# A change to a kernel

A Trainium2 kernel in Tile for eight cores. Each change is traced through the code before it is run; then its result is given, and at the end why.

## The inputs

From the reference program:

~~~python
kernel_name = 'mk_adj_resnorm_d2_adj_r2_da5f37'
~~~

The reference program's inputs, by name, type and shape, before any split over the cores:

~~~text
x: bfloat16 [6144, 128]
adj: bfloat16 [6144, 6144]
L0_gnn_u: bfloat16 [6144, 2]
L0_gnn_W1: bfloat16 [128, 128]
L0_gnn_b1: bfloat16 [128]
L0_gnn_W2: bfloat16 [128, 128]
L0_gnn_b2: bfloat16 [128]
L0_gnn_Wg: bfloat16 [256, 128]
L0_gnn_bg: bfloat16 [128]
L0_gnn_Wn: bfloat16 [128, 2]
L0_gnn_bn: bfloat16 [2]
L0_gnn_g_in: bfloat16 [128]
L0_gnn_b_in: bfloat16 [128]
L0_gnn_g_out: bfloat16 [128]
L0_gnn_b_out: bfloat16 [128]
L1_gnn_weight: bfloat16 [128, 128]
L1_gnn_bias: bfloat16 [128]
~~~

## The kernel

This version passes the check below.

~~~python
import math
import concourse.bass as bass
from concourse import mybir
from concourse.masks import make_identity
from concourse.kernels.custom_comms.mesh import tile_mesh_allgather_device
F32 = mybir.dt.float32
BF = mybir.dt.bfloat16
ALU = mybir.AluOpType
ACT = mybir.ActivationFunctionType
N, D, P, NCORE = 6144, 128, 128, 8
NB = N // P
ROWS = N // NCORE
NJ = ROWS // P
GROUPS = [list(range(NCORE))]
MODES = "PPTTTT"
PIECE = 16
GRP = 8
LN_EPS = 1e-5
MAXN = 1.0 - 0.004
ZCLIP = 1.0 - 2.0 ** -23
ATMAX2 = 2.0 * 1.1334330
TINY = 1e-15
TINY2 = 1e-18
def input_shard_spec():
    rows = ("core_a", "core_b", "hbm")
    return {"adj": (rows, None), "x": (rows, None), "L0_gnn_u": (rows, None)}
def kernel(tc, ins, outs):
    nc = tc.nc
    v, s, g = nc.vector, nc.scalar, nc.gpsimd
    out = outs[0]
    x, adj = ins["x"], ins["adj"]
    def ts(o, i, s1, op0, s2=None, op1=None, eng=v):
        if op1 is None:
            eng.tensor_scalar(o, i, s1, None, op0)
        else:
            eng.tensor_scalar(o, i, s1, s2, op0, op1)
    with (
        tc.sbuf_pool(name="big", bufs=1) as big,
        tc.sbuf_pool(name="nat", bufs=2) as nat,
        tc.sbuf_pool(name="cst", bufs=1) as cst,
        tc.sbuf_pool(name="wk", bufs=4) as wk,
        tc.sbuf_pool(name="sm", bufs=8) as sm,
        tc.psum_pool(name="ps", bufs=1) as ps,
    ):
        s.preload_act_table_set("natural_log_exp_and_others")
        def load(name, shape, ap, eng, dt=BF):
            t = cst.tile(shape, dt, name=name)
            eng.dma_start(out=t[:], in_=ap)
            return t
        col = lambda nm: ins[nm][:].rearrange("(p o) -> p o", o=1)
        row = lambda nm: ins[nm][:].partition_broadcast(P)
        SP = {mybir.EngineType.SP}
        order_sp = tc.manual_schedule(engines=SP)
        order_sp.__enter__()
        xo = load("xo", [P, NJ, D], x.rearrange("(j p) d -> p j d", p=P), nc.sync)
        wn = load("wn", [P, 2], ins["L0_gnn_Wn"][:, :], s)
        gin = load("gin", [P, 1], col("L0_gnn_g_in"), nc.sync)
        bin_ = load("bin", [P, 1], col("L0_gnn_b_in"), s)
        ub = load("ub", [P, NJ, 2], ins["L0_gnn_u"].rearrange("(j p) c -> p j c", p=P), nc.sync)
        bnb = load("bnb", [P, 2], row("L0_gnn_bn"), s)
        gB = load("gB", [P, D], row("L0_gnn_g_in"), nc.sync)
        bB = load("bB", [P, D], row("L0_gnn_b_in"), s)
        aT = [big.tile([P, NB, 2 * P], BF, name=f"aT{c}") for c in range(NJ // 2)]
        aTj = [aT[j // 2][:, :, (j % 2) * P:(j % 2 + 1) * P] for j in range(NJ)]
        anat = {}
        def load_plain(j, pieces):
            if j not in anat:
                anat[j] = nat.tile([P, N], BF, name="anat")
            for q in pieces:
                c0, c1 = q * PIECE * P, (q + 1) * PIECE * P
                nc.sync.dma_start(out=anat[j][:, c0:c1], in_=adj[j * P:(j + 1) * P, c0:c1])
        load_plain(0, range(3))
        load_plain(1, range(1))
        w3 = load("w3", [P, D], ins["L1_gnn_weight"][:, :], nc.sync)
        goutb = load("goutb", [P, D], row("L0_gnn_g_out"), nc.sync)
        boutb = load("boutb", [P, D], row("L0_gnn_b_out"), nc.sync)
        hbias = load("hbias", [P, D], row("L1_gnn_bias"), nc.sync)
        hbcol = load("hbcol", [P, 1], col("L1_gnn_bias"), nc.sync)
        order_sp.__exit__(None, None, None)
        idb = cst.tile([P, P], BF, name="idb")
        make_identity(nc, idb[:])
        wtop = cst.tile([P, 2, D], BF, name="wtop")
        wbot = cst.tile([P, 3, D], BF, name="wbot")
        brow = cst.tile([1, 3, D], BF, name="brow")
        g.dma_start(out=wtop[:, 0, :], in_=ins["L0_gnn_Wg"][0:D, :])
        g.dma_start(out=wtop[:, 1, :], in_=ins["L0_gnn_W1"][:, :])
        g.dma_start(out=wbot[:, 0, :], in_=ins["L0_gnn_Wg"][D:2 * D, :])
        g.dma_start(out=wbot[:, 2, :], in_=ins["L0_gnn_W2"][:, :])
        for i, nm in enumerate(("L0_gnn_bg", "L0_gnn_b1", "L0_gnn_b2")):
            g.dma_start(out=brow[:, i, :], in_=ins[nm][:].unsqueeze(0))
        epst = cst.tile([P, 1], F32, name="epst")
        v.memset(epst[:], LN_EPS)
        tint = cst.tile([P, 1], F32, name="tint")
        v.memset(tint[:], TINY2)
        ones = cst.tile([P, P], F32, name="ones")
        v.memset(ones[:], 1.0)
        onr = cst.tile([1, P], BF, name="onr")
        v.memset(onr[:], 1.0)
        def rstd_(o, var):
            s.activation(o, var, ACT.Ln, bias=epst[:])
            s.activation(o, o, ACT.Exp, scale=-0.5)
        def tanh_of_exp(o):
            ts(o, o, 1.0, ALU.add)
            v.reciprocal(o, o)
            ts(o, o, -2.0, ALU.mult, 1.0, ALU.add)
        wdw = cst.tile([P, 3], F32, name="wdw")
        v.tensor_tensor(wdw[:, 2:3], wn[:, 1:2], wn[:, 0:1], ALU.subtract)
        v.tensor_tensor(wdw[:, 0:1], wdw[:, 2:3], gin[:], ALU.mult)
        v.tensor_tensor(wdw[:, 1:2], wdw[:, 2:3], bin_[:], ALU.mult)
        w3t = cst.tile([P, 4], BF, name="w3t")
        rem = cst.tile([P, 2], F32, name="rem")
        v.tensor_copy(w3t[:, 0:1], wdw[:, 0:1])
        v.tensor_tensor(rem[:, 0:1], wdw[:, 0:1], w3t[:, 0:1], ALU.subtract)
        v.tensor_copy(w3t[:, 1:2], rem[:, 0:1])
        v.tensor_tensor(rem[:, 1:2], rem[:, 0:1], w3t[:, 1:2], ALU.subtract)
        v.tensor_copy(w3t[:, 2:3], rem[:, 1:2])
        uf = cst.tile([P, NJ, 2], F32, name="uf")
        ts(uf[:], ub[:], 1e-10, ALU.max, 1.0, ALU.min)
        s.activation(uf[:], uf[:], ACT.Ln)
        ts(uf[:], uf[:], 0.0, ALU.min, -1.0, ALU.mult)
        ts(uf[:], uf[:], 1e-10, ALU.add)
        s.activation(uf[:], uf[:], ACT.Ln)
        order_pe = tc.manual_schedule(engines={mybir.EngineType.PE})
        order_pe.__enter__()
        pxt = ps.tile([P, GRP, P], BF, name="pt", bufs=2)
        for j in range(NJ):
            nc.tensor.transpose(pxt[:, j, :], xo[:, j, :], idb[:])
        xT = cst.tile([P, NJ, P], BF, name="xT")
        s.copy(xT[:], pxt[:, 0:NJ, :])
        pc = ps.tile([P, 512], F32, name="E3a")[:]
        nc.tensor.matmul(pc[:, 0:2], ones[:], wdw[:, 0:2], start=True, stop=True)
        pdot = ps.tile([P, 512], F32, name="E3b")[:]
        for j in range(NJ):
            for t in range(3):
                nc.tensor.matmul(pdot[:, j:j + 1], xT[:, j, :], w3t[:, t:t + 1],
                                 start=(t == 0 and j == 0), stop=(t == 2), skip_group_check=True)
        cc2 = cst.tile([P, 2], F32, name="cc2")
        bnd = cst.tile([P, 1], F32, name="bnd")
        v.tensor_tensor(bnd[:], bnb[:, 0:1], bnb[:, 1:2], ALU.subtract)
        ts(cc2[:], pc[:, 0:2], -1.0, ALU.mult)
        ngd = cst.tile([P, NJ], F32, name="ngd")
        v.tensor_tensor(ngd[:], uf[:, :, 1], uf[:, :, 0], ALU.subtract)
        ts(ngd[:], ngd[:], cc2[:, 1:2], ALU.add, bnd[:], ALU.add)
        st = cst.tile([P, NJ, 6], F32, name="st")
        mv0 = cst.tile([P, NJ, 2], F32, name="mv0")
        for j in range(NJ):
            v.bn_stats(st[:, j, :], xo[:, j, :])
        for j in range(NJ):
            v.bn_aggr(mv0[:, j, :], st[:, j, :])
        rr = cst.tile([P, NJ], F32, name="rr")
        t1 = cst.tile([P, NJ], F32, name="t1")
        gate = cst.tile([P, NJ], F32, name="gate")
        nmr = cst.tile([P, NJ], F32, name="nmr")
        rstd_(rr[:], mv0[:, :, 1])
        v.scalar_tensor_tensor(t1[:], mv0[:, :, 0], cc2[:, 0:1], pdot[:, 0:NJ], ALU.mult, ALU.add)
        v.scalar_tensor_tensor(nmr[:], mv0[:, :, 0], -1.0, rr[:], ALU.mult, ALU.mult)
        v.tensor_tensor(t1[:], t1[:], rr[:], ALU.mult)
        v.tensor_tensor(gate[:], t1[:], ngd[:], ALU.is_gt)
        xn = cst.tile([P, NJ, D], BF, name="xn")
        xg = cst.tile([P, NJ, D], BF, name="xg")
        gx = cst.tile([P, NJ, D], BF, name="gx")
        H = NJ // 2
        fl = lambda t: t[:].rearrange("p a d -> p (a d)")
        xga = [big.tile([P, NCORE, H, D], BF, name=f"xga{h}") for h in range(2)]
        bc = lambda t: t[:].unsqueeze(1).to_broadcast([P, H, D])
        block = tc.collective(replica_groups=GROUPS, shared_outs=[xga[0][:], xga[1][:]], sems=2)
        cc = block.__enter__()
        def gather(cc, sem, o, i):
            inc = cc.remote_dma_broadcast_einops(o, i, remote_sem=sem, repeat="R p f -> S p R f")
            cc.wait_inc(sem, inc, acquire=[o])
        for h in range(2):
            hs = slice(h * H, (h + 1) * H)
            for j in range(h * H, (h + 1) * H):
                if j % H == 2:
                    s.activation(xn[:, j, :], xo[:, j, :], ACT.Identity, scale=rr[:, j:j + 1], bias=nmr[:, j:j + 1])
                else:
                    ts(xn[:, j, :], xo[:, j, :], mv0[:, j, 0:1], ALU.subtract, rr[:, j:j + 1], ALU.mult)
            v.tensor_tensor(xn[:, hs, :], xn[:, hs, :], bc(gB), ALU.mult)
            v.tensor_tensor(xn[:, hs, :], xn[:, hs, :], bc(bB), ALU.add)
            for j in range(h * H, (h + 1) * H):
                if j % H == 2:
                    s.activation(xg[:, j, :], xn[:, j, :], ACT.Copy, scale=gate[:, j:j + 1])
                else:
                    ts(xg[:, j, :], xn[:, j, :], gate[:, j:j + 1], ALU.mult)
            gather(cc, cc.sems[h], xga[h][:].rearrange("p r j d -> p r (j d)"),
                   xg[:, hs, :].rearrange("p j d -> p (j d)"))
        block.__exit__(None, None, None)
        v.tensor_copy(anat[1][:, PIECE * P:PIECE * P + 1], xg[:, NJ - 1, 0:1])
        order_sp = tc.manual_schedule(engines=SP)
        order_sp.__enter__()
        load_plain(1, [1, 2])
        for j in range(2, NJ):
            if MODES[j] == "T":
                for b0, b1 in ([(0, NB // 2), (NB // 2, NB)] if j == NJ - 1 else [(0, NB)]):
                    nc.sync.dma_start_transpose(out=aTj[j][:, b0:b1, :], in_=adj[j * P:(j + 1) * P, b0 * P:b1 * P])
            else:
                load_plain(j, range(3))
        order_sp.__exit__(None, None, None)
        ncopy = [0]
        def ptrans(j, qs=range(NB // GRP), on=None):
            for q in qs:
                pt = ps.tile([P, GRP, P], BF, name=("pt", "S")[ncopy[0] % 4 // 2], bufs=2)
                for k in range(GRP):
                    b = q * GRP + k
                    nc.tensor.transpose(pt[:, k, :], anat[j][:, b * P:(b + 1) * P], idb[:])
                o = aTj[j][:, q * GRP:(q + 1) * GRP, :]
                if on is s or (on is None and ncopy[0] % 5 in (1, 3)):
                    s.copy(o, pt[:])
                else:
                    v.tensor_copy(o, pt[:])
                ncopy[0] += 1
        v.tensor_copy(gx[:], gate[:].unsqueeze(2).to_broadcast([P, NJ, D]))
        v1T = cst.tile([P, NJ, P], BF, name="v1T")
        gT = cst.tile([P, NJ, P], BF, name="gT")
        x1 = {}
        xta = [big.tile([P, NCORE, D], BF, name=f"xta{j}") for j in range(NJ)]
        oa = [big.tile([P, NCORE, 2, D], BF, name=f"oa{c}") for c in range(NJ // 2)]
        block = tc.collective(replica_groups=GROUPS, sems=2 * NJ,
                              shared_outs=[t[:] for t in xta] + [t[:] for t in oa])
        cc = block.__enter__()
        KO = [(h, R, j) for h in range(2) for R in range(NCORE) for j in range(H)]
        KR = [(h, R, j) for R in range(NCORE) for h in range(2) for j in range(H)]
        pVt = {}
        def aggregate(j, bs=range(NB)):
            if j not in pVt:
                pVt[j] = ps.tile([P, P], F32, name="S", bufs=2)[:] if j % 2 else ps.tile([P, P], F32, name="V")[:]
            for b in bs:
                h, R, jj = KO[b] if j < 1 else KR[b]
                nc.tensor.matmul(pVt[j], xga[h][:, R, jj, :], aTj[j][:, R * NJ + h * H + jj, :],
                                 start=(b == 0), stop=(b == NB - 1), skip_group_check=True)
        def op(eng, cost, dep=True, after=0.0):
            return ("op", eng, cost, dep, after)
        oD = lambda cost, dep=True: op("D", cost, dep)
        oA = lambda cost, dep=True: op("A", cost, dep)
        oE = lambda cost, dep=True, after=0.0: op("E", cost, dep, after)
        oG = lambda cost, dep=True: op("G", cost, dep)
        LAT = {"D": 0.13, "A": 0.14, "E": 0.12, "G": 0.13}
        MARK = {}
        def merge(strands, t0):
            free = dict.fromkeys(LAT, t0)
            live = []
            def spawn(gen, t, rank):
                th = {"g": gen, "ready": t, "prev": t, "rank": rank, "next": None}
                live.append(th)
                step(th)
            def step(th):
                th["next"] = next(th["g"], ("end",))
                settle(th)
            def settle(th):
                while True:
                    nx = th["next"]
                    if nx[0] == "wait":
                        if nx[1] not in MARK:
                            return
                        th["ready"] = max(th["ready"], MARK[nx[1]])
                        th["prev"] = max(th["prev"], MARK[nx[1]])
                    elif nx[0] == "set":
                        MARK[nx[1]] = th["ready"] + nx[2]
                    elif nx[0] == "spawn":
                        spawn(nx[1], th["ready"], th["rank"] + nx[2])
                    else:
                        return
                    th["next"] = next(th["g"], ("end",))
            for rank, gen in strands:
                spawn(gen, t0, rank)
            while live:
                for th in live:
                    settle(th)
                live[:] = [th for th in live if th["next"][0] != "end"]
                best = None
                for th in live:
                    if th["next"][0] != "op":
                        continue
                    _, eng, cost, dep, after = th["next"]
                    t = max(free[eng], th["ready"] if dep else th["prev"], after)
                    if best is None or (t, th["rank"]) < best[0]:
                        best = ((t, th["rank"]), th)
                if best is None:
                    assert not live, [th["next"] for th in live]
                    break
                (t, _), th = best
                _, eng, cost, dep, after = th["next"]
                free[eng] = t + cost
                if dep:
                    th["prev"] = t
                th["ready"] = max(th["ready"], t + cost + LAT[eng])
                step(th)
        tt = v.tensor_tensor
        stt = v.scalar_tensor_tensor
        act = s.activation
        mm = lambda o, l, r, **k: nc.tensor.matmul(o, l, r, skip_group_check=True, **k)
        def stats(t, n, mv):
            b6 = sm.tile([P, 2, 6], F32, name="b6")
            for k in range(n):
                yield oD(.2, k == 0)
                v.bn_stats(b6[:, k, :], t[:, k, :])
            for k in range(n):
                yield oD(.075, k == 0)
                v.bn_aggr(mv[:, k, :], b6[:, k, :])
        def transposed(j, qs, eng, due):
            for q in qs:
                pt = ps.tile([P, GRP, P], BF, name="pt" if eng is s else "S", bufs=2)
                yield oE(.53, False, due[q // 2])
                for k in range(GRP):
                    b = q * GRP + k
                    nc.tensor.transpose(pt[:, k, :], anat[j][:, b * P:(b + 1) * P], idb[:])
                o = aTj[j][:, q * GRP:(q + 1) * GRP, :]
                if eng is s:
                    yield oA(.904)
                    s.copy(o, pt[:])
                else:
                    yield oD(.598)
                    v.tensor_copy(o, pt[:])
                yield ("set", f"T{j}_{q}", 0)
        def mine():
            for src, dst in ((xn, v1T), (gx, gT)):
                pt = ps.tile([P, GRP, P], BF, name="pt", bufs=2)
                yield oE(.4, False)
                for j in range(NJ):
                    nc.tensor.transpose(pt[:, j, :], src[:, j, :], idb[:])
                yield oA(.69)
                s.copy(dst[:], pt[:, 0:NJ, :])
            yield ("set", "own", 0)
        def prepare():
            yield ("wait", "T1_4")
            yield oA(.293)
            act(junk[:], hbias[:], ACT.Square, accum_out=hc[:, 0:1])
            yield oA(.19)
            act(hc[:, 1:2], hc[:, 0:1], ACT.Ln, bias=tint[:])
            yield oA(.095)
            act(hc[:, 2:3], hc[:, 1:2], ACT.Exp, scale=0.5)
            yield oA(.095, False)
            act(hc[:, 3:4], hc[:, 1:2], ACT.Exp, scale=-0.5)
            yield oD(.07)
            ts(hc[:, 2:3], hc[:, 2:3], 40.0, ALU.min)
            yield oA(.095)
            act(hc[:, 2:3], hc[:, 2:3], ACT.Exp, scale=2.0)
            yield oD(.87, False)
            tt(xbo[:], xo[:], boutb[:].unsqueeze(1).to_broadcast([P, NJ, D]), ALU.add)
            yield oD(.07)
            ts(hc[:, 2:3], hc[:, 2:3], 1.0, ALU.add)
            yield oD(.08)
            v.reciprocal(hc[:, 2:3], hc[:, 2:3])
            yield oD(.07)
            ts(hc[:, 2:3], hc[:, 2:3], -2.0, ALU.mult, 1.0, ALU.add)
            yield oD(.07)
            stt(hc[:, 4:5], hc[:, 2:3], MAXN, hc[:, 3:4], ALU.min, ALU.mult)
            yield oD(.13)
            ts(hbc[:], hbcol[:], hc[:, 4:5], ALU.mult)
            yield oD(.2, False)
            ts(hb[:], hbias[:], hc[:, 4:5], ALU.mult)
            yield oD(.07, False)
            tt(hc[:, 5:6], hc[:, 4:5], hc[:, 4:5], ALU.mult)
            yield from weights()
            yield oD(.07)
            tt(hc[:, 5:6], hc[:, 5:6], hc[:, 0:1], ALU.mult)
            yield oD(.07)
            ts(hc[:, 6:7], y2, 1.0, ALU.add)
        def weights():
            pw = ps.tile([P, GRP, P], BF, name="pt", bufs=2)
            yield oE(.1)
            nc.tensor.transpose(pw[:, 0, :], w3[:], idb[:])
            yield oD(.14)
            v.tensor_copy(wx[:, 0:D], pw[:, 0, :])
            pv = ps.tile([P, 256], F32, name="pt", bufs=2)[:]
            yield oE(.05)
            mm(pv[:, 0:1], w3[:], hbc[:], start=True, stop=True)
            yield oD(.07)
            v.tensor_copy(wx[:, D:D + 1], pv[:, 0:1])
            yield oE(.1)
            mm(pv[:, 2:D + 3], negm[:], wx[:, 0:D + 1], start=True, stop=True)
            yield oD(.2)
            tt(wxc[:], wx[:, 0:D + 1], pv[:, 2:D + 3], ALU.add)
            yield ("set", "wx", 0)
        def chain(tiles, tags, go):
            n = len(tiles)
            j0 = tiles[0]
            ks = list(enumerate(tiles))
            W = lambda nm, dt=F32, **kw: wk.tile([P, n, D], dt, name=nm, **kw)[:]
            if go:
                yield ("wait", go)
            pE = []
            for k, j in ks:
                yield oE(.6)
                pE.append(ps.tile([P, 512], F32, name=tags[k])[:])
                mm(pE[k][:, 0:384], onr[:], fl(brow), start=True, stop=False)
                mm(pE[k][:, 0:256], v1T[:, j, :], fl(wtop), start=False, stop=False)
                mm(pE[k][:, 256:384], idb[:], xo[:, j, :], start=False, stop=False)
            yield ("wait", f"V{tiles[-1]}")
            v2T = W("v2T", BF)
            for k, j in ks:
                yield oD(.2, k == 0)
                tt(v2T[:, k, :], pVt[j], gT[:, j, :], ALU.mult)
            yield ("set", f"v2T{j0}", 0)
            for k, j in ks:
                yield oE(.2, k == 0)
                mm(pE[k][:, 0:384], v2T[:, k, :], fl(wbot), start=False, stop=True)
            e = W("e")
            for k, j in ks:
                yield oA(.16, k == 0)
                act(e[:, k, :], pE[k][:, 0:128], ACT.Exp, scale=-1.0)
            yield oD(.07 + .065 * n)
            ts(e, e, 1e18, ALU.min)
            yield oA(.1 + .1 * n)
            act(e, e, ACT.Ln, bias=1.0)
            yield oA(.1 + .1 * n)
            act(e, e, ACT.Exp, scale=-1.0)
            y = W("y")
            for k, j in ks:
                yield oD(.2, k == 0)
                tt(y[:, k, :], e[:, k, :], pE[k][:, 128:256], ALU.mult)
            for k, j in ks:
                yield oD(.2, k == 0)
                tt(y[:, k, :], y[:, k, :], pE[k][:, 256:384], ALU.add)
            yield ("set", f"y{j0}", 0)
            q = sm.tile([P, 32, 2], F32, name="q", bufs=6)
            c = lambda i: q[:, i, 0:n]
            mv = sm.tile([P, 2, 2], F32, name="mv")
            yield from stats(y, n, mv)
            yc = W("yc")
            z = W("z0", BF, bufs=6)
            yield oA(.19)
            act(c(0), mv[:, 0:n, 1], ACT.Ln, bias=epst[:])
            for k, j in ks:
                yield oD(.263, False)
                stt(yc[:, k, :], y[:, k, :], mv[:, k, 0:1], goutb[:], ALU.subtract, ALU.mult)
            yield oA(.095, n == 1)
            act(c(0), c(0), ACT.Exp, scale=-0.5)
            for k, j in ks:
                yield oD(.263, k == 0)
                stt(z[:, k, :], yc[:, k, :], q[:, 0, k:k + 1], xbo[:, j, :], ALU.mult, ALU.add)
            mz = sm.tile([P, 2, 2], F32, name="mz", bufs=6)
            def radius():
                yield from stats(z, n, mz)
                yield ("set", f"mz{j0}", 0)
                yield oA(.19)
                act(c(1), mz[:, 0:n, 1], ACT.Ln, bias=epst[:])
                yield oA(.19, False)
                act(c(2), mz[:, 0:n, 1], ACT.Ln, scale=float(D), bias=tint[:])
                yield ("set", f"l{j0}", 0)
                yield oA(.095)
                act(c(1), c(1), ACT.Exp, scale=-0.5)
                yield oA(.095, False)
                act(c(3), c(2), ACT.Exp, scale=0.5)
                if n == 1:
                    yield oD(.13)
                    ts(c(3), c(3), c(1), ALU.mult, ZCLIP, ALU.min)
                else:
                    yield oD(.07)
                    tt(c(3), c(3), c(1), ALU.mult)
                    yield oD(.07)
                    ts(c(3), c(3), ZCLIP, ALU.min)
                yield oA(.095)
                act(c(4), c(3), ACT.Ln, bias=1.0)
                yield oA(.095, False)
                act(c(3), c(3), ACT.Ln, scale=-1.0, bias=1.0)
                yield oD(.07)
                tt(c(4), c(3), c(4), ALU.subtract)
                yield ("set", f"u{j0}", 0)
                yield ("wait", "pool")
                x1b = W("x1b", BF, bufs=6)
                for k, j in ks:
                    yield oG(.763)
                    ts(x1b[:, k, :], z[:, k, :], mz[:, k, 0:1], ALU.subtract, q[:, 1, k:k + 1], ALU.mult, eng=g)
                for k, j in ks:
                    if j // 2 not in x1:
                        x1[j // 2] = ps.tile([P, 2, P], F32, name=("pt", "pt", "E3b")[j // 2], bufs=(2, 2, 1)[j // 2])
                    p0 = (j % 2) * (P // 2)
                    yield ("wait", "S0")
                    yield ("wait", "num4")
                    yield oE(.14)
                    for h in range(2):
                        mm(x1[j // 2][p0:p0 + P // 2, h, :], idb[:, h:P:2], x1b[:, k, :], start=True, stop=True)
                    yield ("set", f"x1_{j}", 0)
            yield ("spawn", radius(), .1)
            pt = ps.tile([P, GRP, P], BF, name="pt", bufs=2)
            for k, j in ks:
                yield oE(.07, k == 0)
                nc.tensor.transpose(pt[:, k, :], z[:, k, :], idb[:])
            zT = W("zT", BF)
            yield oA(.08 + .08 * n)
            s.copy(zT, pt[:, 0:n, :])
            yield ("wait", "wx")
            if n == 1:
                pM = [pE[0][:, 0:256]]
                pX = pM[0][:, D:D + 1]
            else:
                pM = ps.tile([P, 2, 256], F32, name="mx")
                pX = pM[:, :, D]
                pM = [pM[:, k, :] for k in range(n)]
            for k in range(n):
                yield oE(.1, k == 0)
                mm(pM[k][:, 0:D + 1], zT[:, k, :], wxc[:], start=True, stop=True)
            yield ("set", f"mx{j0}", 0)
            jk = W("jk")
            for k in range(n):
                yield oA(.25, k == 0)
                act(jk[:, k, :], pM[k][:, 0:D], ACT.Square, accum_out=q[:, 5, k:k + 1])
            yield oA(.19)
            act(c(6), c(5), ACT.Ln, bias=tint[:])
            yield ("wait", f"l{j0}")
            yield oD(.07)
            tt(c(5), c(6), c(2), ALU.subtract)
            yield oA(.095, False)
            act(c(6), c(6), ACT.Exp, scale=-0.5)
            yield oA(.095)
            act(c(5), c(5), ACT.Exp, scale=0.5)
            yield oD(.07, False)
            stt(c(8), c(6), 2.0, pX, ALU.mult, ALU.mult)
            yield ("wait", f"u{j0}")
            if n == 1:
                yield oA(.19)
                act(c(7), c(4), ACT.Exp, scale=c(5))
            else:
                yield oD(.07)
                tt(c(7), c(4), c(5), ALU.mult)
                yield oA(.095)
                act(c(7), c(7), ACT.Exp)
            yield oD(.07)
            ts(c(7), c(7), 0.5, ALU.mult, 0.5, ALU.add)
            yield oD(.08)
            v.reciprocal(c(7), c(7))
            yield oD(.07)
            ts(c(7), c(7), -1.0, ALU.add, MAXN, ALU.min)
            yield oD(.08)
            tt(q[:, 9:11, 0:n], q[:, 7:9, 0:n], q[:, 7:8, 0:n].to_broadcast([P, 2, n]), ALU.mult)
            yield oD(.13)
            stt(c(12), c(9), y2, c(10), ALU.add, ALU.add)
            yield oD(.13, False)
            stt(c(13), c(9), y2, c(10), ALU.mult, ALU.add)
            num = W("num")
            def numer():
                yield oD(.13)
                stt(c(18), c(10), y21, c(7), ALU.add, ALU.mult)
                yield oD(.07, False)
                ts(c(19), c(9), -1.0, ALU.mult, 1.0, ALU.add)
                yield oD(.07)
                tt(c(18), c(18), c(6), ALU.mult)
                yield oD(.08, False)
                v.reciprocal(c(20), c(19))
                yield oD(.07)
                tt(c(18), c(18), c(20), ALU.mult)
                for k in range(n):
                    yield oD(.263, k == 0)
                    stt(num[:, k, :], pM[k][:, 0:D], q[:, 18, k:k + 1], hb[:], ALU.mult, ALU.add)
                yield ("set", f"num{j0}", 0)
            yield ("spawn", numer(), .1)
            yield oD(.07)
            ts(c(12), c(12), 0.0, ALU.max)
            yield oD(.07, False)
            ts(c(13), c(13), 1.0, ALU.add, TINY, ALU.max)
            yield oA(.19)
            act(q[:, 14:16, 0:n], q[:, 12:14, 0:n], ACT.Ln, bias=tint[:])
            yield oD(.07)
            tt(c(16), c(14), c(15), ALU.subtract)
            yield oA(.095, False)
            act(c(21), c(19), ACT.Ln, scale=0.5)
            yield oA(.095)
            act(c(16), c(16), ACT.Exp, scale=0.5)
            yield oD(.07, False)
            tt(c(17), c(14), c(15), ALU.add)
            yield oD(.07, False)
            stt(c(17), c(17), -0.5, c(21), ALU.mult, ALU.add)
            yield oD(.07)
            ts(c(16), c(16), MAXN, ALU.min)
            yield oA(.095, False)
            act(c(17), c(17), ACT.Exp)
            yield oA(.095)
            act(c(22), c(16), ACT.Ln, bias=1.0)
            yield oA(.095, False)
            act(c(16), c(16), ACT.Ln, scale=-1.0, bias=1.0)
            yield oD(.07)
            tt(c(22), c(22), c(16), ALU.subtract)
            yield ("wait", f"num{j0}")
            xt = W("xt", BF)
            for k, j in ks:
                yield oD(.256, k == 0)
                ts(xt[:, k, :], num[:, k, :], q[:, 22, k:k + 1], ALU.mult, q[:, 17, k:k + 1], ALU.mult)
                gather(cc, cc.sems[j], xta[j][:], xt[:, k, :])
                yield ("set", f"xt{j}", 2.9)
                if j == 2:
                    yield ("set", "pool", .8)
                if j == NJ - 1:
                    yield ("set", "xs", 0)
        outv = out.rearrange("(r c p h) d -> c p r (h d)", c=NJ // 2, p=P, h=2)
        pS = {}
        def l1(i, j, Rs):
            pr, h = divmod(i, 2)
            if i not in pS:
                if pr == 1:
                    pS[i] = pS[h, "bank"][:, 1, :]
                elif pr == 0:
                    pS[h, "bank"] = ps.tile([P, 2, P], F32, name="S", bufs=2)
                    pS[i] = pS[h, "bank"][:, 0, :]
                elif h == 0:
                    pS[i] = ps.tile([P, P], F32, name="V")[:]
                else:
                    pS[i] = ps.tile([P, 512], F32, name="E3a")[:, 0:P]
            for R in Rs:
                mm(pS[i], aT[pr][:, R * NJ + j, h:2 * P:2], xta[j][:, R, :],
                   start=(j == 0 and R == 0 and pr != 1), stop=(j == NJ - 1 and R == NCORE - 1))
        def finish(tiles):
            n = len(tiles)
            ks = list(enumerate(tiles))
            yield ("wait", f"S{tiles[-1]}")
            q = sm.tile([P, 10, 2], F32, name="q1")
            c = lambda k: q[:, k, 0:n]
            R_ = wk.tile([P, 2, P], F32, name="R_", bufs=6)
            j1 = wk.tile([P, 2, P], F32, name="j1", bufs=6)
            j2 = wk.tile([P, 2, P], F32, name="j2", bufs=6)
            for k, i in ks:
                yield oA(.16, k == 0)
                act(R_[:, k, :], pS[i], ACT.Relu)
                yield oA(.25, False)
                act(j1[:, k, :], pS[i], ACT.Square, accum_out=q[:, 0, k:k + 1])
            for k, i in ks:
                yield oD(.202, False)
                stt(j2[:, k, :], R_[:, k, :], 1.0, R_[:, k, :], ALU.mult, ALU.mult, accum_out=q[:, 1, k:k + 1])
            yield oA(.19)
            act(q[:, 2:4, 0:n], q[:, 0:2, 0:n], ACT.Ln, bias=tint[:])
            yield oD(.07)
            stt(c(4), c(2), ATMAX2, c(3), ALU.max, ALU.subtract)
            yield oA(.095, False)
            act(c(6), c(3), ACT.Exp, scale=-0.5)
            yield oA(.095)
            act(c(5), c(4), ACT.Exp, scale=-0.5)
            yield oA(.095)
            act(c(5), c(5), ACT.Exp, scale=-2.0 * math.exp(0.5 * ATMAX2))
            yield oD(.07)
            ts(c(5), c(5), 0.5, ALU.mult, 0.5, ALU.add)
            yield oD(.08)
            v.reciprocal(c(5), c(5))
            yield oD(.07)
            ts(c(5), c(5), -1.0, ALU.add, MAXN, ALU.min)
            yield oD(.07)
            tt(c(5), c(5), c(6), ALU.mult)
            z = wk.tile([P, 2, D], F32, name="z", bufs=6)
            for k, i in ks:
                yield ("wait", f"x1_{i // 2 * 2}")
                yield ("wait", f"x1_{i // 2 * 2 + 1}")
                yield oD(.263, k == 0)
                stt(z[:, k, :], R_[:, k, :], q[:, 5, k:k + 1], x1[i // 2][:, i % 2, :], ALU.mult, ALU.add)
            mv = sm.tile([P, 2, 2], F32, name="mv1")
            yield from stats(z, n, mv)
            yield oA(.19)
            act(c(7), mv[:, 0:n, 1], ACT.Ln, bias=epst[:])
            yield oA(.095)
            act(c(7), c(7), ACT.Exp, scale=-0.5)
            o = wk.tile([P, 2, D], BF, name="o", bufs=6)
            for k, i in ks:
                pr, h = divmod(i, 2)
                yield oD(.256, k == 0) if tiles[0] != 0 else oG(.763, k == 0)
                ts(o[:, k, :], z[:, k, :], mv[:, k, 0:1], ALU.subtract, q[:, 7, k:k + 1], ALU.mult,
                   eng=v if tiles[0] != 0 else g)
                gather(cc, cc.sems[NJ + i], oa[pr][:, :, h, :], o[:, k, :])
                yield ("set", f"o{i}", 0)
                if h == 1:
                    nc.sync.dma_start(out=outv[pr], in_=oa[pr][:].rearrange("p r h d -> p r (h d)"))
        def spine():
            MARK["V0"] = 25.6
            for j, t in ((1, 0), (2, 33.37), (3, 38.77), (4, 44.42), (5, 47.37)):
                for b in range(0, NB, 4):
                    if MODES[j] == "P" and (j > 1 or b >= 2 * GRP):
                        yield ("wait", f"T{j}_{b // GRP}")
                    yield oE(.265, False, t if j < 5 or b < NB // 2 else 50.47)
                    aggregate(j, range(b, b + 4))
                yield ("set", f"V{j}", .1)
            order = [(i, j) for j in range(2) for i in range(4)] + [(i, j) for i in (4, 5) for j in range(2)]
            order += [(i, j) for j in (2, 3) for i in range(NJ)] + [(i, j) for i in range(NJ) for j in (4, 5)]
            for i, j in order:
                yield ("wait", f"xt{j}")
                if i >= 4:
                    yield ("wait", "v2T5" if i == 4 else "num3")
                for R in (0, 4):
                    yield oE(.265, False, 54.57)
                    l1(i, j, range(R, R + 4))
                if j == NJ - 1:
                    yield ("set", f"S{i}", .1)
                if j == 3:
                    yield ("set", "l1_3", 0)
        xbo = cst.tile([P, NJ, D], F32, name="xbo")
        junk = cst.tile([P, D], F32, name="junk")
        hc = cst.tile([P, 8], F32, name="hc")
        hb = cst.tile([P, D], F32, name="hb")
        y2, y21 = hc[:, 5:6], hc[:, 6:7]
        hbc = cst.tile([P, 1], BF, name="hbc")
        wx = cst.tile([P, 130], BF, name="wx")
        negm = cst.tile([P, P], BF, name="negm")
        v.memset(negm[:], -1.0 / P)
        wxc = cst.tile([P, D + 1], BF, name="wxc")
        ts(wbot[:, 1, :], wbot[:, 2, :], -1.0, ALU.mult)
        tt(brow[:, 1, :], brow[:, 1, :], brow[:, 2, :], ALU.subtract)
        order = tc.manual_schedule(engines={mybir.EngineType.DVE, mybir.EngineType.Activation})
        order.__enter__()
        ptrans(0)
        ptrans(1, range(0, 2))
        aggregate(0)
        C1 = (0, 28.0, 29.6)
        merge([(-1, transposed(1, (2, 4), s, C1)), (-1, transposed(1, (3, 5), v, C1)), (0, mine()), (1, prepare()),
               (0, chain([0], ("E3a",), "own")), (1, chain([1], ("E3b",), "own")), (2, chain([2], ("mx",), "own")),
               (3, chain([3], ("E3a",), "num0")), (4, chain([4], ("E3b",), "num1")), (5, chain([5], ("mx",), "num2")),
               *((6 + i, finish([i])) for i in range(NJ)), (10, spine())], 25.6)
        order.__exit__(None, None, None)
        order_pe.__exit__(None, None, None)
        block.__exit__(None, None, None)
~~~

## The check

Each version is built for the chip and then run in the instruction-level simulator with its race detector on. The run must end, and the outputs must be finite and agree with the reference within bounds. A version can fail by a data race, a semaphore race, a deadlock, NaN or inf, wrong values, a read of memory that it has not written, or a refusal by the build. The simulator fills memory that was never written with NaN and refuses most reads of bytes that still belong to an earlier tile. Tile gives a tile its slot at its first write; tiles of one tag take their slots in the order in which the code first writes them, while other ready work may be reordered; a deadlock over slots is found when the kernel is built.

## Change 1, to the kernel above

~~~diff
--- before.py
+++ after.py
@@ -665,19 +665,16 @@
                     yield oE(.265, False, t if j < 5 or b < NB // 2 else 50.47)
                     aggregate(j, range(b, b + 4))
                 yield ("set", f"V{j}", .1)
-            order = [(i, j) for j in range(2) for i in range(4)] + [(i, j) for i in (4, 5) for j in range(2)]
-            order += [(i, j) for j in (2, 3) for i in range(NJ)] + [(i, j) for i in range(NJ) for j in (4, 5)]
-            for i, j in order:
+        def layer1(i):
+            yield ("wait", (None, "v2T5", "first0", "first1", "v2T4", "num3")[i] or "V0")
+            for j in range(NJ):
                 yield ("wait", f"xt{j}")
-                if i >= 4:
-                    yield ("wait", "v2T5" if i == 4 else "num3")
                 for R in (0, 4):
                     yield oE(.265, False, 54.57)
                     l1(i, j, range(R, R + 4))
-                if j == NJ - 1:
-                    yield ("set", f"S{i}", .1)
-                if j == 3:
-                    yield ("set", "l1_3", 0)
+                    if i < 2 and j == 0 and R == 0:
+                        yield ("set", f"first{i}", 0)
+            yield ("set", f"S{i}", .1)
         xbo = cst.tile([P, NJ, D], F32, name="xbo")
         junk = cst.tile([P, D], F32, name="junk")
         hc = cst.tile([P, 8], F32, name="hc")
@@ -698,8 +695,9 @@
         C1 = (0, 28.0, 29.6)
         merge([(-1, transposed(1, (2, 4), s, C1)), (-1, transposed(1, (3, 5), v, C1)), (0, mine()), (1, prepare()),
                (0, chain([0], ("E3a",), "own")), (1, chain([1], ("E3b",), "own")), (2, chain([2], ("mx",), "own")),
-               (3, chain([3], ("E3a",), "num0")), (4, chain([4], ("E3b",), "num1")), (5, chain([5], ("mx",), "num2")),
-               *((6 + i, finish([i])) for i in range(NJ)), (10, spine())], 25.6)
+               (4, chain([3], ("E3a",), "num0")), (4, chain([4], ("E3b",), "num1")), (4, chain([5], ("mx",), "num2")),
+               *((6 + i, finish([i])) for i in range(NJ)), (10, spine()),
+               *((11 + i, layer1(i)) for i in range(NJ))], 25.6)
         order.__exit__(None, None, None)
         order_pe.__exit__(None, None, None)
         block.__exit__(None, None, None)
~~~

### Trace

1. The diff, hunk by hunk.
   - Hunk 1 removes the `order` list and the loop over it from `spine()`. It adds `layer1(i)`, six generators that each run `j` = 0..5 for one output tile. Touched: PSUM tags `S` (2 slots), `V` (1), `E3a` (1), the dictionary `pS`, and the marks `first0`, `first1`, `S{i}`. Mark `l1_3` disappears.
   - Hunk 2 changes the rank of chain 3 from 3 to 4 and of chain 5 from 5 to 4, and adds the six strands at ranks 11 to 16. No shape, semaphore or SBUF tile changes.

2. Do all waits have a setter? `l1_3` has no `("wait", "l1_3")` in the printed code, so its removal strands nobody. The new first waits are `V0` (i=0, through `None or "V0"`), `v2T5`, `first0`, `first1`, `v2T4`, `num3`. `MARK["V0"]` is set in `spine()`; `v2T{j0}` and `num{j0}` are set in each chain; `first{i}` is set for i = 0, 1 after R=0 of j=0. `S{i}` is set once per strand. The assertion `assert not live` finds no strand left waiting, because `first1` needs only `v2T5` and `xt0`, and chain 5 waits only on `num2`, `V5`, `wx` and its own marks before `xt5`.

3. Does the Python dictionary hold the bank when tiles 2 and 3 ask for it? For i=2, `divmod` gives pr=1, h=0, and `pS[0, "bank"][:, 1, :]` is read. `pS[0, "bank"]` is made in `l1(0, 0, range(0, 4))`, which runs after the `yield oE` and before `yield ("set", "first0", 0)`. Tile 3 pairs with `first1` in the same way. No missing key.

4. Do the accumulation bits survive the new interleaving? The flag is `start=(j == 0 and R == 0 and pr != 1)`. In bank 0 the only start is tile 0's first matmul; tile 2 never starts. The output spans 128 partitions, so that start clears the bits of the whole 2 KiB bank in all four quadrants, which is the zero region the Trainium skill's PSUM page describes. Tile 2's columns 128..255 then overwrite first and add afterwards. Tile 2 emits nothing before `first0`, and PE keeps emission order under `order_pe`. Had tile 2 run first, tile 0's start would have wiped its bits; `first0` excludes that. Bank 1 is the same with `first1`. Tiles 4 and 5 have banks of their own and start at j=0, R=0. Six j times eight R gives 48 products per tile, as before.

5. Slots of tag `S`. The last earlier users are `pVt[3]` and `pVt[5]`. Bank 0 needs one of them free. Could its first matmul stand on PE before the reader `tt(v2T[:, k, :], pVt[j], ...)` of tile 3 is emitted? Strand 0 first waits for `xt0`, set 2.9 after chain 0's last product, and its cost op carries `after` 54.57. Chain 3 starts at `num0`, which precedes `xt0`'s final product by a string of small ops, and `V3` falls near 38.77 + 12·0.265 = 41.95. Its remaining needs are one 0.6 PE op and one DVE op, so `v2T3` is emitted well before. `pVt[5]` is first written from 47.37, and its second half from 50.47 ends near 52.1, also before 54.57. Bank 1 now waits for `v2T5` explicitly, where the old loop leaned on time. Strand 0 has rank 11 and cannot be later than strand 1 at equal time, so bank 0 is written first.

6. Slots of `V` and `E3a`. Tile 4 takes `V` after `pVt[4]`; its last reader is chain 4's multiply, emitted before `v2T4` is set. The old guard `v2T5` was a different mark, but `v2T4` names the actual reader. Tile 5 takes `E3a` after chain 3, whose `pM` is `pE[0][:, 0:256]`; the last read is the `num` line, followed by `("set", "num3", 0)`, with `jk` and `pX` reads emitted earlier. Both close.

7. Tiles `x1`. Pairs 0 and 1 take both `pt` slots and keep them until `finish`. A later `pt` user would hang. Each x1 matmul waits for `S0`, and strand 0 reaches `S0` only after `xt0` through `xt5`; every chain's `pt` transpose and its `s.copy(zT, ...)` are emitted before its `xt`. `weights()` sets `wx` before any chain gets that far, so its `pt` tiles are past too. Pair 2 uses `E3b` after `num4`. No hang.

8. Reads and writes of one bank. After `S0`, `finish([0])` reads `pS[0]` on ScalarE while strand 2 may still write columns of the same bank. The skill says a bank × quadrant shared by two engines collides. The two views belong to one tile, and dependency tracking serializes same-bank pairs of different engines in emission order. As the emission order is a legal order for every engine, that adds no cycle.

9. Order of the outputs. `finish` with h=1 issues `nc.sync.dma_start(out=outv[pr], in_=oa[pr]...)`, which needs the h=0 gather emitted earlier. Could `S1` come before `S0`, or `finish(1)` overtake `finish(0)`? At each available `j` the strands compete with the same `xt` mark, and rank 11 beats 12, 13 beats 14, 15 beats 16. The differing first waits are over long before `xt5`: `v2T4` and `num3` are both met before then. So even strands end first, at least 0.53 ahead. `finish` strands run identical op sequences with ranks 6 + i, so the later one stays behind at each engine. `finish([0])` ends on `oG`, but GpSimd's six x1b ops depend on `u` and `pool`, and their last input precedes `xt5` and its 2.9 delay; the last op of `finish([0])` is not held past that of `finish([1])`. The shorter spacing of S marks does not invert a pair.

10. The rank change. Chains 3, 4 and 5 share rank 4, ties going to list order. Their starts are `num0`, `num1`, `num2` and their data `V3`, `V4`, `V5` fall several microseconds apart. Could three `pt` transposes be emitted before the first copy? That needs all three chains within about a microsecond at the same place; `V3` near 42, `V4` near 47.6 and `V5` near 52 keep them apart, though exact merged times are not computed here. Tag `num` has 4 slots: the fifth needs `xt0` emitted, long past when chain 4's numerator comes. Tags `q`, `mz`, `z0`, `x1b` have 6 slots for 6 chains.

11. Cross-core waits. Each `l1(i, j)` is emitted after `xt{j}`'s gather, and all cores run the same program. A PE wait on `xta[j]` depends only on instructions emitted earlier on every core, so the new order makes no cycle.

12. Weighing. No certain fault was found. The riskiest access is tile 2's unstarted accumulation in bank 0; it closes with `yield ("set", f"first{i}", 0)` after tile 0's start. The remaining risk is a slot cycle from shifted merge times, in `pt` or `S`, which would be a deadlock. The forecast is that the version passes.

Verdict before the run: it passes the check (chance of passing: 85 in 100).

### Result

The version read memory that it had not written, or went out of bounds.

~~~text
concourse.bass_interp.WorkerFailure: Worker process crashed during simulation: 1 (exit code 1), 2 (exit code 1), 3 (exit code 1), 4 (exit code 1), 5 (exit code 1), 6 (exit code 1), 7 (exit code 1), 8 (exit code 1)
Worker 1 raised RuntimeError: Attempt to read data for sbuf tensor q_952 (id: 113) accessed memory that's uninitialized
(The other workers' errors are in this exception's `raised`, and on stderr.)
~~~

## Trying a fix

The message names an unwritten read in `q_952`, a tile `q` of `chain`; which chain is not printed. Inside `q` only one cross-strand read of a value written after the spawn has no mark: the main strand emits `act(c(21), c(19), ACT.Ln, scale=0.5)`, while `c(19)` is written in spawned `numer()`. That strand ranks 0.1 lower and needs two turns on `D`; the reader waits for no mark. Formerly chain 3's numerator, 3.1, beat chain 4 at 4 and chain 5 at 5. The change makes all three chains rank 4 and their numerators 4.1, so on a busy engine other chains, and the main strand itself, likely pass the writer. Dependencies follow emission, so the reader gets unwritten bytes. A mark after the write, awaited before the read, holds at any rank. The output DMA relies likewise on its partner's emission; existing mark `o{i}` can guard it.

~~~diff
--- before.py
+++ after.py
@@ -535,4 +535,5 @@
                 yield oD(.07, False)
                 ts(c(19), c(9), -1.0, ALU.mult, 1.0, ALU.add)
+                yield ("set", f"den{j0}", 0)
                 yield oD(.07)
                 tt(c(18), c(18), c(6), ALU.mult)
@@ -554,4 +555,5 @@
             yield oD(.07)
             tt(c(16), c(14), c(15), ALU.subtract)
+            yield ("wait", f"den{j0}")
             yield oA(.095, False)
             act(c(21), c(19), ACT.Ln, scale=0.5)
@@ -656,4 +658,5 @@
                 yield ("set", f"o{i}", 0)
                 if h == 1:
+                    yield ("wait", f"o{i - 1}")
                     nc.sync.dma_start(out=outv[pr], in_=oa[pr][:].rearrange("p r h d -> p r (h d)"))
         def spine():
~~~

`den{j0}` places the write of `c(19)` before its reader in every chain. The numerator waits for no mark, so the main strand cannot be stranded; `o0`, `o2` and `o4` come from strands that do not wait for their partners. No tile or semaphore is added. Small shifts in merged times could still expose a slot cycle in `pt` or `S`, or a fault the crash hid, but the version was already built with nearly the same order, so passing is likely. Chance of passing: 84 in 100.

The patched version passed the check.

The run confirms the patched version, which was not run on a chip; it does not name the chain behind `q_952`. The patch cures the fault and keeps the new strands and ranks. `den{j0}` withholds merge orders that emit the read first. The `o{i - 1}` hunk was not tested alone and may be unneeded. `xbo`, read before `("wait", "wx")`, and `y2` and `y21`, written after `wx` is set, still rest on estimated times.

## Why change 1 failed

The merge emits each strand's instructions by simulated time and rank, and Tile draws dependencies from the order of emission: the code's `merge` and the message decide the case. Before the change, only estimated time and rank put the write of `c(19)` first. A chip would be harmed too: with the read emitted first, nothing makes it follow the write, so `c(17)` and then `xt` would be scaled from stale SBUF.

The trace in hindsight. Step 10 went wrong. It weighed the rank change only for tile slots, and kept chains 3 to 5 apart by the times of `V3`, `V4` and `V5`, with "exact merged times are not computed here". It did not list the cross-strand reads inside a chain. Step 2 checked that every wait has a setter, but not that every value passed between a chain and its spawned strand after the spawn has a wait. `c(2)` has `l{j0}`, `c(4)` has `u{j0}` and `num` has `num{j0}`; `c(19)` had none, and `("wait", f"num{j0}")` stands after its read.

Step 8's use of emission order is sound for the PSUM bank it treats; it does not protect a value whose writer is emitted after its reader. Step 5's argument for bank 0 and step 9's for the output order rest on estimated times and ranks, not on marks. Step 9's "identical op sequences" does not hold for the output op, as its next sentence half admits: it is `oG` for tile 0 and `oD` for the others. The patched version puts a mark on the output order. Step 12 named a slot cycle as the remaining risk, so its forecast left out a read emitted before its write.

To carry over. When a change alters ranks or strands in a merge that decides emission order, list every value one strand writes and another reads. Require a mark, set after the write and awaited before the read, unless the write is emitted before the reader's strand is spawned; timing that kept them in order before does not carry over.
